# A change to a kernel

A Trainium2 kernel in raw Bass. Each change is traced through the code before it is run; then its result is given, and at the end why.

## The inputs

From the reference program:

~~~python
kernel_name = 'mk_conv_preact_d4_conv_nchw64_3fa3f0'
~~~

The reference program's inputs, by name, type and shape:

~~~text
x: float32 [32, 64, 112, 112]
L0_conv_weight: float32 [64, 64, 3, 3]
L0_conv_alpha: float32 [64, 1, 1]
L1_conv_weight: float32 [64, 64, 64, 64, 2]
L2_conv_weight: float32 [64, 64, 7, 7]
L2_conv_bias: float32 [64]
L3_conv_qkv_w: float32 [192, 64]
L3_conv_qkv_b: float32 [192]
L3_conv_proj_w: float32 [64, 64]
L3_conv_proj_b: float32 [64]
L3_conv_scale: float32 [1, 1, 64]
L3_conv_pos_enc: float32 [1, 64, 64]
L3_conv_dwc_w: float32 [8, 1, 5, 5]
L3_conv_dwc_b: float32 [8]
~~~

## The kernel

This version passes the check below. Parts that the changes do not touch are left out, as marked.

~~~python
from contextlib import ExitStack
import numpy as np
import concourse.bass as bass
from concourse import mybir
ALU = mybir.AluOpType
ACT = mybir.ActivationFunctionType
AX = mybir.AxisListType
F32 = mybir.dt.float32
F16 = mybir.dt.float16
BF16 = mybir.dt.bfloat16
P = 128
C = 64
WS = 8
HEADS = 72
H = W = 112
J = H // 2
PIX = J * W
KH = H // 2
KW = W // 2 + 1
# ... lines 20 to 22 left out
ROWS = 4
# ... lines 24 to 27 left out
def above_zero(count):
    return not isinstance(count, int) or count > 0
# ... lines 30 to 35 left out
def constants():
# ... lines 37 to 56 left out
    taps = np.zeros((P, 25, P))
# ... lines 58 to 72 left out
        for odd in range(2):
# ... lines 74 to 83 left out
def local_conv_and_forward_dft(nc, B, x, weight, alpha, cst, x1, xf):
    with ExitStack() as ctx:
        sb = lambda name, shape, dt=F32: ctx.enter_context(nc.sbuf_tensor("a_" + name, shape, dt))
        sem = lambda name: ctx.enter_context(nc.semaphore("a_" + name))
# ... lines 88 to 98 left out
        ident = sb("ident", [P, P])
# ... lines 100 to 138 left out
        def _(sp):
# ... lines 140 to 148 left out
            def turn(n):
# ... lines 150 to 154 left out
                for hp in range(2):
                    src = x1[bass.ds(n, 1)].rearrange("b hp c j w -> hp (b j) c w")[hp]
                    sp.dma_start(xh[J * hp:J * hp + J], src).then_inc(xh_in, 16)
# ... lines 158 to 189 left out
        def _(dve):
# ... lines 191 to 217 left out
            def conv(n, odd):
                if above_zero(16 * n):
                    dve.wait_ge(x1_out, 16 * n)
                for c in range(CHUNKS):
                    half, at = divmod(ROWS * c, J // 2)
                    here = slice(C * half, C * half + C)
                    dve.wait_ge(conv_done, n * CHUNKS + (c + 1))
                    for hp in range(2):
                        rows = slice(C * hp, C * hp + C)
                        ins = dve.scalar_tensor_tensor(
                            x1s[rows, ROWS * c:ROWS * c + ROWS], ps[rows, c % 3, 0:N4].rearrange("p (a w) -> p a w", a=ROWS),
                            alph[rows], xc[here, odd, 2 * at + hp:2 * (at + ROWS):2], ALU.mult, ALU.add)
                    ins.then_inc(x1_done, 1)
                dve.wait_ge(x1_done, (n + 1) * CHUNKS)
                for c in range(CHUNKS):
                    ins = dve.bn_stats(bn[:, c], x1s[:, ROWS * c:ROWS * c + ROWS].rearrange("p a w -> p (a w)"))
                ins.then_inc(conv_at, 1)
                moments(sty[:, odd], conv_at, 2 * n).then_inc(x1_stats, 1)
            def rest(n, odd):
# ... lines 237 to 241 left out
                dve.scalar_tensor_tensor(gst[:, 2:3], gst[:, 0:1], gst[:, 0:1], gst[:, 1:2],
                                         ALU.mult, ALU.subtract).then_inc(rest_at, 1)
# ... lines 244 to 246 left out
                dve.tensor_scalar(gst[:, 3:4], gst[:, 2:3], -1.0, GN_EPS, ALU.mult, ALU.add).then_inc(x1_var, 1)
# ... lines 248 to 250 left out
                dve.scalar_tensor_tensor(dc[:], gst[:, 0:1], -float(H), rstd[:], ALU.mult, ALU.mult).then_inc(x1_rstd, 1)
                dve.wait_ge(x1_rstd, n + 1)
                dve.wait_ge(dft_copied, n * GROUPS + (C // 4 + 1))
                dve.tensor_tensor(freq[0:C, 0, 0:1], freq[0:C, 0, 0:1], dc[0:C], ALU.add).then_inc(dc_done, 1)
            overlapped(dve, B, prep, conv, rest)
        @block.scalar
        def _(act):
            act.wait_ge(pads, 1)
            def prep(n, odd):
                act.wait_ge(x_mean, n + 1)
                act.activation(negm[:, odd:odd + 1], ps[:, 3, 0:1], ACT.Copy, scale=-1.0).then_inc(neg_mean, 1)
# ... lines 262 to 264 left out
                for half in range(2):
                    here, at = slice(C * half, C * half + C), J // 2 * half
                    act.activation(signs[C:P, odd, at:at + J // 2, 1:W + 1], xc[here, odd, 0:J:2], ACT.Sign,
                                   bias=negm[here, odd:odd + 1]).then_inc(signed, 1)
                    act.activation(signs[0:C, odd, at + 1:at + 1 + J // 2, 1:W + 1], xc[here, odd, 1:J:2], ACT.Sign,
                                   bias=negm[here, odd:odd + 1]).then_inc(signed, 1)
            def rest(n, odd):
                for g in range(C // 4):
                    act.wait_ge(dft_done, n * GROUPS + (g + 1))
                    act.activation(yw[0:W, :, :, 4 * g:4 * g + 4].rearrange("w r k c -> w c k r"),
                                   ps[0:W, 4 + g % 3, 0:4 * H].rearrange("w (c k r) -> w c k r", c=4, r=2),
                                   ACT.Copy).then_inc(dft_copied, 1)
# ... lines 277 to 281 left out
                for g in range(KP // 4):
                    act.wait_ge(dft_done, n * GROUPS + (C // 4 + g + 1))
                    act.activation(freq[:, 4 * g:4 * g + 4, 0:FR],
                                   ps[:, 4 + (C // 4 + g) % 3, 0:4 * FR].rearrange("p (k f) -> p k f", k=4), ACT.Copy,
                                   scale=rstd[:]).then_inc(dft_copied, 1)
            overlapped(act, B, prep, lambda n, odd: None, rest)
        @block.tensor
        def _(pe):
# ... lines 290 to 295 left out
            def prep(n, odd):
# ... lines 297 to 299 left out
                pe.matmul(ps[:, 3, 0:2], group[:], stx[:, odd], start=True, stop=True,
                          skip_group_check=True).then_inc(x_mean, 1)
            def conv(n, odd):
                pe.wait_ge(signed, 4 * (n + 1))
                for c in range(CHUNKS):
                    if above_zero(n * CHUNKS + max(c - 2, 0)):
                        pe.wait_ge(x1_done, n * CHUNKS + max(c - 2, 0))
                    for t in range(6):
                        pr, kx = divmod(t, 3)
                        ins = pe.matmul(ps[:, c % 3, 0:N4], wst[:, pr, kx].rearrange("p q o -> p (q o)"),
                                        signs[:, odd, ROWS * c + pr:ROWS * c + pr + ROWS, kx:kx + W],
                                        start=(t == 0), stop=(t == 5))
                    ins.then_inc(conv_done, 1)
            def rest(n, odd):
# ... lines 314 to 316 left out
                pe.matmul(ps[:, 7, 0:2], group[:], sty[:, odd], start=True, stop=True,
                          skip_group_check=True).then_inc(x1_group, 1)
# ... lines 319 to 326 left out
                for g in range(KP // 4):
                    pe.wait_ge(dft_copied, n * GROUPS + (C // 4 if g == 0 else C // 4 + g - 2))
                    for k in range(4 * g, 4 * g + 4):
                        for r in range(2):
                            ins = pe.matmul(ps[:, 4 + (C // 4 + g) % 3, FR * (k % 4):FR * (k % 4) + FR],
                                            yw[0:W, r, 2 * k:2 * k + 2].rearrange("w k c -> w (k c)"), fw[:, r],
                                            start=(k % 4 == 0 and r == 0), stop=(k % 4 == 3 and r == 1),
                                            skip_group_check=True)
                    ins.then_inc(dft_done, 1)
            overlapped(pe, B, prep, conv, rest)
def mix_frequencies(nc, B, weight, xf, yf):
    with ExitStack() as ctx:
        sb = lambda name, shape, dt=F32: ctx.enter_context(nc.sbuf_tensor("b_" + name, shape, dt))
        sem = lambda name: ctx.enter_context(nc.semaphore("b_" + name))
# ... lines 341 to 351 left out
        PER = min(BANK // (2 * B), 8)
# ... lines 353 to 388 left out
        def take(eng, copy, half, between):
            def body(k, odd):
                if above_zero(8 * (k - odd)):
                    eng.wait_ge(stored[odd], 8 * (k - odd))
                for g in range(GROUPS):
                    lo, hi = g * PER, min(g * PER + PER, KW)
# ... lines 395 to 424 left out
        def _(pe):
            def body(k, odd):
                pe.wait_ge(loaded[odd], 24 * (k + (2 - odd)))
                pe.wait_ge(turned, k + 1)
                for g in range(GROUPS):
                    lo, hi = g * PER, min(g * PER + PER, KW)
# ... lines 431 to 434 left out
                    for f in range(lo, hi):
                        at = 2 * B * (f - lo)
                        for r, src in ((0, xs), (1, xj)):
                            for half in range(2):
                                rows = slice(C * half, C * half + C)
                                ins = pe.matmul(ps[rows, 4 * half + g % 4, at:at + 2 * B], wt[rows, odd, :, f, r],
                                                src[rows, odd, :, f], start=(f == lo and r == 0),
                                                stop=(f == hi - 1 and r == 1), skip_group_check=True)
                                if f == hi - 1 and r == 1:
# ... lines 444 to 451 left out
Q7 = W // (2 * WS)
QTOK = Q7 * 2 * TOK
QW = W // 4
PW = QW + 2
CROWS = 8
RING = 24
NQ = CROWS * QW
PRODUCTS = (("o", 0, 2), ("o", 2, 2), ("o", 1, 2), ("a", 1, 2), ("a", 0, 2), ("a", 2, 2), ("c", 1, 2), ("c", 0, 2),
# ... lines 460 to 462 left out
PLANE = {"c": 0, "o": 3, "a": 6}
E_AT, X0_AT, X2_AT, SLOTS = 9, 7, 13, 14
HALVES = 3
FIRST_TAP = [sum(taps for _, _, taps in PRODUCTS[:p]) for p in range(len(PRODUCTS))]
# ... lines 467 to 474 stand in the diff
    with ExitStack() as ctx:
        sb = lambda name, shape, dt=F32: ctx.enter_context(nc.sbuf_tensor("w_" + name, shape, dt))
        sem = lambda name: ctx.enter_context(nc.semaphore("w_" + name))
        ps = ctx.enter_context(nc.psum_tensor("w_ps", [P, 8, BANK], F32))
        conv_w = sb("conv_w", [P, C, 49])
        parts = sb("parts", [C, C, 7, TAPS])
        taps = sb("taps", [P, 25, P])
# ... lines 482 to 488 left out
        scale = sb("scale", [P, C])
# ... lines 490 to 496 left out
        cleared, turned, put, bias_sum = sem("cleared"), sem("turned"), sem("put"), sem("bias_sum")
        soft_done, scaled_up, split, reordered = sem("soft_done"), sem("scaled_up"), sem("split"), sem("reordered")
        LOADS = [
            (to["ident"][:], cst["ident"]), (to["group"][:], cst["group"]), (to["head"][:], cst["head"]),
            (to["inv_h"][:], cst["inv_h"].rearrange("p (r h) -> p r h", r=2)), (to["inv_w"][:], cst["inv_w"]),
# ... lines 502 to 524 left out
        def _(pool):
            pool.memset(to["wst"][:], 0.0).then_inc(cleared, 1)
        @block.scalar
        def _(act):
            done = Count()
            act.wait_ge(loaded, 16 * len(LOADS))
            act.activation(soft[:], scale[:], ACT.Abs).then_inc(act_at, 1)
            act.wait_ge(act_at, done.next())
            act.activation(soft[:], soft[:], ACT.Exp, scale=-1.0).then_inc(act_at, 1)
            act.wait_ge(act_at, done.next())
            act.activation(soft[:], soft[:], ACT.Ln, bias=1.0).then_inc(soft_done, 1)
        @block.tensor
        def _(pe):
# ... lines 538 to 541 left out
            pe.transpose(ps[0:C, 7, P + C:2 * P], pw_turned[:], to["ident"][0:C, 0:C]).then_inc(turned, 1)
# ... lines 543 to 550 left out
            pe.wait_ge(put, 1)
# ... lines 552 to 555 left out
        def _(dve):
# ... lines 557 to 569 left out
            dve.tensor_scalar(conv_w[:], conv_w[:], up[:], 256.0, ALU.mult, ALU.mult).then_inc(dve_at, 1)
# ... lines 571 to 586 left out
            dve.scalar_tensor_tensor(soft[:], scale[:], 0.0, soft[:], ALU.max, ALU.add).then_inc(dve_at, 1)
# ... lines 588 to 590 left out
            dve.tensor_tensor(qkvb[:, C:2 * C], qkvb[:, C:2 * C], pos[:], ALU.add).then_inc(dve_at, 1)
# ... lines 592 to 598 left out
            for r in range(2):
                rows = slice(C * r, C * r + C)
                for k in range(2):
                    dve.tensor_tensor(to["wqkv"][rows, k], ps[0:C, 7, C * k:C * k + C], inv_sc[0:C], ALU.mult)
                dve.tensor_copy(by_place(to["wqkv"][rows, 2]), by_head(ps[0:C, 7, P:P + C]))
                ins = dve.tensor_copy(to["wproj"][rows], ps[0:C, 7, P + C:2 * P])
            ins.then_inc(put, 1)
            for ky in range(7):
# ... lines 607 to 609 left out
                for q in range(2):
                    pr, rp = divmod(ky + q, 2)
                    high = to["wst"][C * rp:C * rp + C, 0, pr, :, q]
                    dve.tensor_copy(high, got).then_inc(dve_at, 1)
                    dve.wait_ge(dve_at, done.next())
                    ins = dve.tensor_tensor(to["wst"][C * rp:C * rp + C, 1, pr, :, q], got, high, ALU.subtract)
                ins.then_inc(split, 1)
            for t in range(25):
                for d in range(WS):
                    if t == 0:
                        ins = dve.tensor_scalar(to["spread"][:, d], taps[:, t], stencil[:, d, t:t + 1], None, ALU.mult)
                    else:
                        ins = dve.scalar_tensor_tensor(to["spread"][:, d], taps[:, t], stencil[:, d, t:t + 1],
                                                       to["spread"][:, d], ALU.mult, ALU.add)
                ins.then_inc(dve_at, 1)
                dve.wait_ge(dve_at, done.next())
# ... lines 626 to 632 stand in the diff
        for odd in range(2):
            bring(2 * t + (1 + odd), 1 - odd)
            both(2 * t + (1 + odd), 1 - odd, True)
    bring(0, 0)
    both(0, 0, False)
# ... lines 638 to 641 left out
def large_conv_and_attention(nc, B, args, cst, x1, yf, out):
    with ExitStack() as keep:
        sb = lambda name, shape, dt=F32: keep.enter_context(nc.sbuf_tensor("c_" + name, shape, dt))
        ident = sb("ident", [P, P])
# ... lines 646 to 648 left out
        inv_w = sb("inv_w", [P, W])
# ... lines 650 to 659 left out
        prepare_weights(nc, args, cst, dict(
            ident=ident, group=group, head=head, inv_h=inv_h, inv_w=inv_w, wst=wst, unscale=unscale,
            cbias=cbias, wqkv=wqkv, wproj=wproj, bqk=bqk, bv=bv, epsc=epsc, spread=spread, pbias=pbias))
        sem = lambda name: keep.enter_context(nc.semaphore("c_" + name))
        ps = keep.enter_context(nc.psum_tensor("c_ps", [P, 8, BANK], F32))
        xr = sb("xr", [P, 2, J, W])
# ... lines 666 to 669 left out
        tn = sb("tn", [P, 2, SLOTS, ROWS, PW])
# ... lines 671 to 677 left out
        nrm = sb("nrm", [P, 2, 2])
# ... lines 679 to 688 left out
        inv = sb("inv", [P, 2, Q7, WS])
        att = qt[:].rearrange("p (q r d h) -> p q r d h", q=Q7, r=2, d=WS)
        att_t = att.rearrange("p q r d h -> p (q r) (d h)")
        dw = sq[:].rearrange("p r q k c -> p (r q k c)")[:, 0:QTOK].rearrange("p (d w h) -> p d w h", d=WS, h=WS)
        o2 = kvm[:].rearrange("p w q x -> p (w q x)")[:, 0:8 * W].rearrange("p (j x) -> p j x", j=8)
# ... lines 694 to 700 stand in the diff
        s = type("Semaphores", (), {n: sem(n) for n in names})
        block = keep.enter_context(nc.Block())
        spans = [(ROWS * k, min(ROWS * (k + 1), J + 3)) for k in range(NCH)]
        def ring(k):
            lo, hi = spans[k]
            at = lo % RING
            places = [(at, hi - lo)]
# ... lines 708 to 713 stand in the diff
            return xr[:, odd, CROWS * c:CROWS * c + CROWS].rearrange("p j (i r) -> p r j i", r=4)
        @block.sync
        def _(sp):
            def load_ys(n):
                if above_zero(16 * n):
                    sp.wait_ge(s.c1_done, 16 * n)
                    sp.nop(nofuse=True)
# ... lines 721 to 723 left out
            def load_x1(n, odd, a):
                sp.dma_start(xr[:, odd, 8 * a:8 * a + 8],
                             x1[bass.ds(n, 1)].rearrange("b hp c j w -> (b hp c) j w")[:, 8 * a:8 * a + 8]
                             ).then_inc(x1_in[odd], 16)
            def load_next(t, odd, a):
                p = (odd + a) % 2
                sp.wait_ge(out_done[p], (A7 * t + ((A7 * odd + a - p) // 2 + 1)) * 32)
                sp.nop(nofuse=True)
                load_x1(2 * t + (2 + odd), odd, a)
            def store(t, odd, more):
                n = 2 * t + odd
                for a in range(A7):
                    sp.wait_ge(s.xo_done, n * A7 + (a + 1))
                    sp.nop(nofuse=True)
                    for hp in range(2):
                        dst = out[bass.ds(n, 1), :, 16 * a:16 * a + 16].rearrange(
                            "b c (j hp) w -> hp (b c) j w", hp=2)[hp]
                        sp.dma_start(dst, xr[C * hp:C * hp + C, odd, 8 * a:8 * a + 8]).then_inc(out_done[(odd + a) % 2], 16)
# ... lines 742 to 760 left out
                sp.wait_ge(out_done[p], B // 2 * (A7 * 32))
        @block.tensor
        def _(pe):
            at = [0]
            pe.wait_ge(s.ones, 1)
# ... lines 766 to 780 stand in the diff
                            pe.wait_ge(s.t_taken, NT * (chunk - 1) + 1)
                        elif c and p % 2 == 0:
# ... lines 783 to 794 stand in the diff
            def stats(count, which):
                pe.wait_ge(s.stats_done, count + 1)
                if above_zero(count):
                    pe.wait_ge(s.rstd_done, count)
                pe.matmul(ps[:, STAT_BANK[which], 0:2], group[:], st[:], start=True, stop=True).then_inc(s.grouped, 1)
            def bring(n, odd):
                row = (n - 1) * A7
                if above_zero(row):
                    numerator(row - 1)
                pe.wait_ge(s.ys_in, 32 * (n + 1))
                if above_zero(n):
# ... lines 806 to 814 stand in the diff
                        pe.nop(nofuse=True)
                    for o in range(4 * g, 4 * g + 4):
                        for r in range(2):
                            ins = pe.matmul(ps[64 * r:64 * r + 64, CONV_BANKS[g % 4], H * (o % 4):H * (o % 4) + H],
                                            ys[0:120, o, 0:FP:2], inv_h[0:120, r],
                                            start=(o % 4 == 0), stop=(o % 4 == 3), skip_group_check=True)
# ... lines 821 to 826 left out
                for g in range(CHUNKS):
                    pe.wait_ge(s.x2_done, n * CHUNKS + max(g - 3, 0))
                    for j in range(4 * g, 4 * g + 4):
                        ins = pe.matmul(ps[:, CONV_BANKS[g % 4], W * (j % 4):W * (j % 4) + W],
                                        z[:, 2 * j:2 * j + 2].rearrange("p h c -> p (h c)"), inv_w[:],
                                        start=(j % 4 == 0), stop=(j % 4 == 3), skip_group_check=True)
                    ins.then_inc(s.c2_done, 1)
                if above_zero(n):
                    project(row, 0)
                    if above_zero(row):
# ... lines 837 to 844 stand in the diff
                    if above_zero(l):
                        pe.wait_ge(s.qt_taken, l)
                else:
                    pe.wait_ge(s.qk_taken, 4 * l + g)
                for q in range(2 * g, min(2 * g + 2, Q7)):
                    for r in range(2):
                        rows = slice(C * r, C * r + C)
                        ins = pe.matmul(ps[:, 2 + r, 3 * C * (q % 2):3 * C * (q % 2) + 3 * C],
                                        xn[rows, 2 * q:2 * q + 2].rearrange("p w t -> p (w t)"),
                                        wqkv[rows].rearrange("p k c -> p (k c)"),
                                        start=(q % 2 == 0), stop=(q % 2 == 1 or q == Q7 - 1), skip_group_check=True)
                ins.then_inc(s.qkv_done, 1)
            def numerator(l):
                pe.wait_ge(s.kvm_done, 2 * l + 2)
                pe.nop(nofuse=True)
                for q in range(Q7):
                    for w in range(2):
                        for r in range(2):
                            rows = slice(C * r, C * r + C)
                            ins = pe.matmul(ps[TOK * w:TOK * w + TOK, 4 + r, HEADS * q:HEADS * q + HEADS],
                                            qt[rows, P * q + TOK * w:P * q + TOK * w + TOK], kvm[rows, w, q],
                                            start=(q == 0), stop=(q == Q7 - 1), skip_group_check=True)
                ins.then_inc(s.num_done, 1)
            def turn_back(l):
                pe.wait_ge(s.att_done, l + 1)
                for q in range(Q7):
                    ins = pe.transpose(ps[:, 4 + q // 4, P * (q % 4):P * (q % 4) + P],
                                       att[:, q].rearrange("p r d h -> p (r d h)"), ident[:])
                ins.then_inc(s.turned_back, 1)
            def give_back(l):
                pe.wait_ge(s.back_taken, l + 1)
                pe.nop(nofuse=True)
                for y in range(2):
                    for r in range(2):
                        rows = slice(C * r, C * r + C)
                        ins = pe.matmul(ps[C * y:C * y + C, 4 + r, 0:N4], wproj[rows],
                                        att_t[rows].rearrange("p w (y x) -> p y w x", y=WS)[:, 4 * y:4 * y + 4],
                                        start=True, stop=True, skip_group_check=True)
                ins.then_inc(s.proj_done, 1)
            def attend(l, a, conv):
                pieces = PIECES if a else FIRST_PIECES
                if a:
                    project(l, 0)
                    numerator(l - 1)
                    for g in range(1, 4):
                        conv(pieces[g - 1])
                        project(l, g)
                    conv(pieces[3])
# ... lines 893 to 898 stand in the diff
                    ins = pe.transpose(ps[:, 2 + q // 4, P * (q % 4):P * (q % 4) + P],
                                       cube[:, q, 0].rearrange("p r c -> p (r c)"), ident[:])
                ins.then_inc(s.qt_done, 1)
                pe.wait_ge(s.qk_taken, 4 * l + 4)
                if above_zero(l):
                    pe.wait_ge(s.o2_done, l)
                for d in range(WS):
                    ins = pe.matmul(ps[:, 4 + d // 4, 112 * (d % 4):112 * (d % 4) + 112], spread[:, d],
                                    v[:, d].rearrange("p w h -> p (w h)"),
                                    start=(d % 4 == 0), stop=(d % 4 == 3), skip_group_check=True)
                ins.then_inc(s.dwc_done, 1)
                conv(pieces[6])
                pe.wait_ge(s.dw_taken, l + 1)
                pe.wait_ge(s.scaled, l + 1)
                pe.nop(nofuse=True)
                for w in range(2):
                    rows = slice(TOK * w, TOK * w + TOK)
                    for q in range(Q7):
                        for r in range(2):
                            ins = pe.matmul(ps[C * r:C * r + C, 4 + w, HEADS * q:HEADS * q + HEADS],
                                            cube[rows, q, 1, r], v[rows, :, 2 * q + r],
                                            start=(q == 0), stop=(q == Q7 - 1), skip_group_check=True)
                    ins.then_inc(s.kv_done, 1)
                conv(CONV_MMS)
# ... lines 923 to 929 left out
            def last(n, odd):
                row = (n - 1) * A7
                numerator(row - 1)
                turn_back(row - 1)
# ... lines 934 to 940 stand in the diff
                numerator(row + A7 - 1)
                turn_back(row + A7 - 1)
                give_back(row + A7 - 1)
            image_steps(pe, B, bring, both, last)
        @block.scalar
        def _(act):
            def deviation(count):
                act.wait_ge(s.var_done, count + 1)
                act.activation(gst[:, 3:4], gst[:, 3:4], ACT.Sqrt).then_inc(s.std_done, 1)
            def bring(n, odd):
                if above_zero(n * A7):
# ... lines 952 to 960 stand in the diff
                                   ps[:, CONV_BANKS[g % 4], 0:4 * H].rearrange("p (o h) -> p o h", o=4), ACT.Copy
                                   ).then_inc(s.c1_taken, 1)
                if above_zero(n):
                    deviation(2 * n - 1)
# ... lines 965 to 992 stand in the diff
                    return
                act.wait_ge(s.padded, n * NCH + (k + 1))
                if k >= 6:
                    act.wait_ge(s.prod_done, (n * A7 + ((k - 6) // 2 + 1)) * NP)
                for at, rows in ring(k):
                    ins = act.activation(xp[:, 0, :, at:at + rows].rearrange("p k j w -> p k (j w)"),
                                         tn[:, k % 2, 0:9, 0:rows].rearrange("p k j w -> p k (j w)"), ACT.Copy)
                ins.then_inc(s.hi_done, 1)
            def window_rows(l, a, odd):
                if above_zero(4 * l):
                    act.wait_ge(s.qkv_done, 4 * l)
                for wr in range(2):
                    for hp in range(2):
                        ins = act.activation(
                            xn[C * wr:C * wr + C].rearrange("p w (j hp x) -> p hp j w x", hp=2, x=WS)[:, hp],
                            xr[C * hp:C * hp + C, odd, 8 * a + 4 * wr:8 * a + 4 * wr + 4].rearrange(
                                "p j (w x) -> p j w x", x=WS),
                            ACT.Identity, scale=nrm[C * hp:C * hp + C, 1, 0:1], bias=nrm[C * hp:C * hp + C, 1, 1:2])
                ins.then_inc(s.xn_done, 1)
            def take_b(n, c, first):
                chunk = n * A7 + c
                act.wait_ge(s.prod_done, NP * chunk + (2 if first else 4))
                if above_zero(chunk):
                    act.wait_ge(s.x3_done, chunk)
                if first:
                    act.activation(bs[:, 0:2].rearrange("p f x -> p (f x)"), sums(c, 0, 2), ACT.Identity, scale=unscale[:]
                                   ).then_inc(s.b_taken, 2)
                else:
                    act.activation(bs[:, 2], sums(c, 2), ACT.Identity, scale=unscale[:], bias=cbias[:]
                                   ).then_inc(s.b_taken, 1)
            def turned(l):
                act.wait_ge(s.turned_back, l + 1)
                act.activation(att_t.rearrange("p w t -> p (w t)"),
                               ps[:, 4:6].rearrange("p b x -> p (b x)")[:, 0:QTOK], ACT.Copy).then_inc(s.back_taken, 1)
            def give(l):
# ... lines 1028 to 1030 left out
                for y in range(2):
                    for hp in range(2):
                        ins = act.activation(
                            o2[C * hp:C * hp + C].rearrange("p (r b j) x -> p b r j x", r=2, b=2)[:, y],
                            ps[C * y:C * y + C, 4:6, 0:N4].rearrange("p r (j hp x) -> p hp r j x", hp=2, x=W)[:, hp],
                            ACT.Identity, bias=pbias[C * y:C * y + C])
# ... lines 1037 to 1043 stand in the diff
                if above_zero(l):
# ... lines 1045 to 1050 stand in the diff
                conv(False)
                act.wait_ge(s.q3_done, l + 1)
                act.wait_ge(s.k3_done, l + 1)
                act.wait_ge(s.s2_done, l + 1)
                act.activation(sq[:], cube[:].rearrange("p q k r c -> p r q k c"), ACT.Square).then_inc(s.u6_done, 1)
# ... lines 1056 to 1063 left out
                act.activation(qt[:], ps[:, 2:4].rearrange("p b x -> p (b x)")[:, 0:QTOK], ACT.Copy
# ... lines 1065 to 1067 left out
                act.activation(dw[:, :].rearrange("p (b d) w h -> p b (d w h)", b=2), ps[:, 4:6, 0:QTOK // 2], ACT.Copy
                               ).then_inc(s.dw_taken, 1)
                high(1)
            def both(n, odd, attention):
                if attention:
                    for a in range(A7):
                        attend((n - 1) * A7 + a, a, 1 - odd,
                               lambda first: take_b(n, a, first),
                               lambda: [padded_chunk(n, odd, EARLY + 2 * a + k) for k in range(2)],
                               lambda k: high_part(n, EARLY + 2 * a + k))
# ... lines 1078 to 1084 left out
            def last(n, odd):
# ... lines 1086 to 1088 left out
                if above_zero(2 * n):
                    act.wait_ge(s.rstd_done, 2 * n)
# ... lines 1091 to 1097 left out
        def _(dve):
            dve.wait_ge(s.ones, 1)
            def norm(which, count, bn):
# ... lines 1101 to 1111 left out
                dve.scalar_tensor_tensor(gst[:, 2:3], gst[:, 0:1], gst[:, 0:1], gst[:, 1:2],
                                         ALU.mult, ALU.subtract).then_inc(s.bn_at, 1)
                dve.wait_ge(s.bn_at, count * 4 + 3)
                dve.tensor_scalar(gst[:, 3:4], gst[:, 2:3], -1.0, GN_EPS, ALU.mult, ALU.add).then_inc(s.var_done, 1)
                dve.wait_ge(s.std_done, count + 1)
                dve.reciprocal(nrm[:, which, 0:1], gst[:, 3:4]).then_inc(s.bn_at, 1)
                dve.wait_ge(s.bn_at, count * 4 + 4)
                dve.scalar_tensor_tensor(nrm[:, which, 1:2], gst[:, 0:1], -1.0, nrm[:, which, 0:1],
                                         ALU.mult, ALU.mult).then_inc(s.rstd_done, 1)
            def bring(n, odd):
                if above_zero(n):
                    if above_zero((n - 1) * A7):
                        dve.wait_ge(s.xn_done, (n - 1) * A7)
# ... lines 1125 to 1131 left out
                for c in range(CHUNKS):
                    dve.wait_ge(s.c2_done, n * CHUNKS + (c + 1))
                    here = xr[:, odd, ROWS * c:ROWS * c + ROWS].rearrange("p a w -> p (a w)")
                    dve.tensor_tensor(here, ps[:, CONV_BANKS[c % 4], 0:N4], here, ALU.add).then_inc(s.x2_done, 1)
                    if c:
                        x2_stats(n, odd, c - 1)
                x2_stats(n, odd, CHUNKS - 1)
# ... lines 1139 to 1159 stand in the diff
                             ).then_inc(s.x2_stats, 1)
            def differ(n, k):
                if k >= NCH:
                    return
                lo, hi = spans[k]
                e = tn[:, k % 2, E_AT:E_AT + 3, 0:hi - lo]
                o = tn[:, k % 2, PLANE["o"]:PLANE["o"] + 3, 0:hi - lo, 1:PW]
                a = tn[:, k % 2, PLANE["a"]:PLANE["a"] + 3, 0:hi - lo, 0:PW - 1]
                c = tn[:, k % 2, PLANE["c"]:PLANE["c"] + 3, 0:hi - lo, 0:PW - 1]
                dve.wait_ge(s.differed, n * NCH + (k + 1))
                dve.tensor_tensor(a, e[:, :, :, 0:PW - 1], o, ALU.subtract)
                dve.tensor_tensor(c, e[:, :, :, 1:PW], o, ALU.subtract).then_inc(s.padded, 1)
            def low_part(n, k):
                if k >= NCH:
                    return
                dve.wait_ge(s.hi_done, n * NCH + (k + 1))
                for at, rows in ring(k):
                    ins = dve.tensor_tensor(xp[:, 1, :, at:at + rows].rearrange("p k j w -> p k (j w)"),
                                            tn[:, k % 2, 0:9, 0:rows].rearrange("p k j w -> p k (j w)"),
                                            xp[:, 0, :, at:at + rows].rearrange("p k j w -> p k (j w)"), ALU.subtract)
                ins.then_inc(s.lo_done, 1)
            def take_t(n, odd, c, p):
                chunk = n * A7 + c
                kind, f, _ = PRODUCTS[p]
                dve.wait_ge(s.prod_done, NP * chunk + min(2 * (p // 2) + 2, NP))
                if f == 1:
                    here = sm[:, int(kind == "c")]
                    if kind == "a":
                        dve.wait_ge(s.b_taken, NB * (chunk + 1))
                    if above_zero(chunk):
                        dve.wait_ge(s.x3_done, chunk)
# ... lines 1191 to 1195 left out
                ins.then_inc(s.t_taken, 1)
            def x3_stats(n, odd, c):
                dve.wait_ge(s.x3_done, n * A7 + (c + 1))
# ... lines 1199 to 1201 left out
            def take_qkv(l, g):
                q, n = 2 * g, min(2, Q7 - 2 * g)
                got = ps[:, 2:4, 0:3 * C * n].rearrange("p r (q x) -> p r q x", q=n)
                dve.wait_ge(s.qkv_done, 4 * l + (g + 1))
                dve.tensor_tensor(qk[:, :, q:q + n].rearrange("p r q k c -> p r q (k c)"), got[:, :, :, 0:2 * C],
                                  bqk[:].rearrange("p k c -> p (k c)").unsqueeze(1).unsqueeze(1).to_broadcast(
                                      [P, 2, n, 2 * C]), ALU.add)
                for r in range(2):
                    ins = dve.tensor_tensor(
                        v[:, 0:WS, 2 * q + r:2 * q + 2 * n:2].rearrange("p d q h -> p q d h"),
                        got[:, r, :, 2 * C:3 * C].rearrange("p q (d h) -> p q d h", h=WS),
                        bv[:].rearrange("p (d h) -> p d h", h=WS).unsqueeze(1).to_broadcast([P, n, WS, WS]),
                        ALU.add)
                ins.then_inc(s.qk_taken, 1)
            def relu(l):
                dve.wait_ge(s.qk_taken, 4 * l + 4)
                flat = qk[:].rearrange("p r q k c -> p (r q k) c")
                dve.scalar_tensor_tensor(flat, flat, 0.0, epsc[:].unsqueeze(1).to_broadcast([P, 4 * Q7, C]),
                                         ALU.max, ALU.add).then_inc(s.u_done, 1)
            def divide(l):
                num = ps[:, 4:6, 0:HEADS * Q7].rearrange("p r (q x) -> p r q x", q=Q7)
                dve.wait_ge(s.num_done, l + 1)
                for r in range(2):
                    ins = dve.scalar_tensor_tensor(
                        inv[:, r], fac[:, Q7 * r:Q7 * r + Q7, 0].unsqueeze(2).to_broadcast([P, Q7, WS]), TOK * EPS,
                        num[:, r, :, C:HEADS], ALU.mult, ALU.add)
# ... lines 1228 to 1230 left out
            def multiply(l):
# ... lines 1232 to 1235 left out
                for r in range(2):
                    ins = dve.tensor_tensor(att[:, :, r], num[:, r, :, 0:C].rearrange("p q (d h) -> p q d h", h=WS),
                                            inv[:, r].unsqueeze(2).to_broadcast([P, Q7, WS, WS]), ALU.mult)
                ins.then_inc(s.mul_done, 1)
            def add_depthwise(l):
                dve.wait_ge(s.mul_done, l + 1)
                dve.wait_ge(s.dw_taken, l + 1)
                here = att.rearrange("p q r d h -> p d (q r) h")
                dve.tensor_tensor(here, dw, here, ALU.add).then_inc(s.att_done, 1)
            def attend(l, a, conv, conv_before, pad, stats):
# ... lines 1246 to 1260 stand in the diff
                keys = cube[:, :, 1].rearrange("p q r c -> p r q c")
                dve.wait_ge(s.u2_done, l + 1)
                dve.tensor_reduce(sums(s2), squares(sq), AX.X, ALU.add).then_inc(s.s2_done, 1)
                stats()
                conv(3)
                dve.wait_ge(s.u6_done, l + 1)
                dve.tensor_reduce(sums(s6), squares(sq), AX.X, ALU.add).then_inc(s.s6_done, 1)
# ... lines 1268 to 1271 left out
                dve.tensor_tensor(fac[:, :, 0], fac[:, :, 0], s6[:, :, 0], ALU.mult)
                dve.tensor_tensor(fac[:, :, 1], fac[:, :, 1], s2[:, :, 1], ALU.mult).then_inc(s.ratio_done, 1)
                pad("low", 0)
                dve.wait_ge(s.f_done, l + 1)
                dve.tensor_tensor(keys, keys, fac[:, :, 1].rearrange("p (r q) -> p r q", r=2).unsqueeze(3).to_broadcast(
                    [P, 2, Q7, C]), ALU.mult).then_inc(s.scaled, 1)
                conv(4)
                conv(5)
                pad("differ", 1)
# ... lines 1281 to 1283 left out
                for w in range(2):
                    dve.wait_ge(s.kv_done, 2 * l + (w + 1))
                    dve.tensor_tensor(kvm[:, w], ps[:, 4 + w, 0:HEADS * Q7].rearrange("p (q x) -> p q x", q=Q7),
                                      head[:].unsqueeze(1).to_broadcast([P, Q7, HEADS]), ALU.mult).then_inc(s.kvm_done, 1)
# ... lines 1288 to 1310 left out
            def last(n, odd):
# ... lines 1312 to 1318 left out
                for g in range(4):
                    take_qkv(row, g)
# ... lines 1321 to 1328 left out
        def _(pool):
            pool.memset(tn[:], 0.0)
            pool.memset(ys[:], 0.0).then_inc(s.zeros, 1)
            pool.memset(v[:, WS], 1.0).then_inc(s.ones, 1)
            def bring(n, odd):
                if above_zero((n - 1) * A7):
                    add_out(n * A7 - (A7 + 1), A7 - 1, odd)
                for k in range(EARLY):
                    differ(n, k)
            def differ(n, k):
                if k >= NCH:
                    return
                lo, hi = spans[k]
# ... lines 1342 to 1347 stand in the diff
                pool.tensor_tensor(at(PLANE["o"])[:, :, 1:PW], at(X2_AT)[:, :, 0:PW - 1], at(PLANE["o"] + 1)[:, :, 1:PW],
                                   ALU.subtract)
                pool.tensor_tensor(at(PLANE["o"] + 2)[:, :, 1:1 + QW], at(X0_AT)[:, :, 1:1 + QW],
                                   at(PLANE["o"] + 1)[:, :, 1:1 + QW], ALU.subtract).then_inc(s.differed, 1)
            def add_conv(n, odd, c, half):
                chunk = n * A7 + c
                here = phases(xr, odd, c)[:, 2 * half:2 * half + 2]
                apart = lambda t: t.rearrange("p (j i) -> p j i", j=CROWS)
                pool.wait_ge(s.t_taken, NT * chunk + HALVES * (half + 1))
                pool.nop(nofuse=True)
                pool.tensor_tensor(here, apart(sm[:, half]).unsqueeze(1).to_broadcast([P, 2, CROWS, QW]), here, ALU.add
                                   ).then_inc(s.added, 1)
                pool.wait_ge(s.added, 2 * chunk + (half + 1))
                pool.nop(nofuse=True)
                ins = pool.tensor_tensor(here, bs[:, 0:2].rearrange("p f (j i) -> p f j i", j=CROWS), here, ALU.add)
                if half:
                    ins.then_inc(s.x3_done, 1)
            def add_out(l, a, odd):
                pool.wait_ge(s.o2_done, l + 1)
                pool.nop(nofuse=True)
                here = xr[:, odd, 8 * a:8 * a + 8]
                pool.tensor_tensor(here, o2, here, ALU.add).then_inc(s.xo_done, 1)
            def attend(l, a, odd, conv, conv_before, pad):
                pad()
                conv_before()
                pool.wait_ge(s.u2_done, l + 1)
                pool.nop(nofuse=True)
# ... lines 1375 to 1432 left out
~~~

## The check

Each version is built for the chip and then run in the instruction-level simulator with its race detector on. The run must end, and the outputs must be finite and agree with the reference within bounds. A version can fail by a data race, a semaphore race, a deadlock, NaN or inf, wrong values, a read of memory that it has not written, or a refusal by the build. The simulator fills memory that was never written with NaN and refuses most reads of bytes that still belong to an earlier tile. The race detector takes semaphore waits and drains, with what follows from them, as order. Queue order serves between TensorE's matmuls and transposes, except in the row-tile case below; on another engine it does not order a compute instruction's write after an earlier compute instruction's read, whatever the distance. It also counts as data races, when nothing orders them, two engines on one PSUM bank and 32-partition quadrant, reads included; two matmuls from different row tiles of one tiling mode into one bank and quadrant; and two Pool instructions in which different Q7 cores both read or both write the same 16 partitions, the cores being counted from each operand's start partition. A wait on an engine's compute instruction covers its earlier compute instructions. Most reads of SBUF or PSUM bytes last written under another tensor's name are refused, padding included.

## Change 1, to the kernel above

~~~diff
--- before.py
+++ after.py
@@ -467,8 +467,11 @@
 TAPS = sum(taps for _, _, taps in PRODUCTS)
 CONV_MMS = TAPS * 4 * 3
 NP = len(PRODUCTS)
+ORDER = [(p, i) for p in range(NP) for i in range(12 * PRODUCTS[p][2])]
+FIRST_ORDER = sorted(ORDER, key=lambda o: o[0] < NP - 1 and o[1] >= 3 * PRODUCTS[o[0]][2] or 2 * (o[0] == NP - 1))
 NB, NT = HALVES, NP - HALVES
 EARLY = 4
+HALF_ROWS = ((slice(0, C), slice(C, P), 2), (slice(C, P), slice(0, C), 1))
 NCH = 15
 EPS = 1e-6
 def prepare_weights(nc, args, cst, to):
@@ -626,7 +629,7 @@
             dve.wait_ge(bias_sum, 1)
             dve.tensor_tensor(to["pbias"][:], ps[:, 7, 0:1], pb[:], ALU.add)
 PIECES = (14, 26, 38, 52, 72, 112, 188)
-FIRST_PIECES = (0, 0, 0, 0, 0, 100, 188)
+FIRST_PIECES = (0, 40, 0, 64, 0, 150, 188)
 STAT_BANK = (4, 2)
 def image_steps(eng, images, bring, both, last):
     def step(t):
@@ -694,7 +697,7 @@
         x1_in = [sem("x1_in0"), sem("x1_in1")]
         out_done = [sem("out_done0"), sem("out_done1")]
         names = """ys_in zeros c1_done c1_taken c2_done differed padded x2_done bn_at stats_done grouped var_done std_done
-            rstd_done normed hi_done lo_done prod_done b_taken t_taken added x3_done xn_done qkv_done qk_taken
+            rstd_done normed normed_low hi_done lo_done prod_done b_taken t_taken added x3_done xn_done qkv_done qk_taken
             u_done u2_done s2_done q3_done k3_done u6_done s6_done ratio_at ratio_done f_done scaled dwc_done qt_done qt_taken
             kv_done kvm_done num_done den_done inv_done ones x2_stats mul_done att_done turned_back back_taken
             proj_done o2_done xo_done dw_taken bn3_done""".split()
@@ -708,6 +711,10 @@
             if lo and at == 0:
                 places.append((RING, 3))
             return places
+        def pad_put(k):
+            return tn[:, k % 2, PLANE["o"] + 1:SLOTS:X0_AT - PLANE["o"] - 1, :, 1:1 + QW]
+        def pad_get(odd):
+            return xr[:, odd].rearrange("p j (i r) -> p r j i", r=4)
         def sums(c, p, n=1):
             return ps[:, CONV_BANKS[(GROUPS * c + p // 2) % 4], NQ * (p % 2):NQ * (p % 2) + NQ * n]
         def phases(xr, odd, c):
@@ -766,15 +773,14 @@
             def conv_some(n, upto):
                 while at[0] < upto:
                     c, i = divmod(at[0], CONV_MMS)
-                    p = max(q for q in range(NP) if 12 * FIRST_TAP[q] <= i)
+                    p, i = FIRST_ORDER[i] if c == 0 else ORDER[i]
                     kind, f, taps = PRODUCTS[p]
-                    i -= 12 * FIRST_TAP[p]
                     t, part = divmod(i, 3)
                     pr, k = divmod(t, taps)
                     chunk = n * A7 + c
                     if i == 0:
                         if p == 0:
-                            pe.wait_ge(s.lo_done, n * NCH + min(2 * c + 3, NCH))
+                            pe.wait_ge(s.lo_done, n * NCH + (2 if c == 0 else min(2 * c + 3, NCH)))
                         if p == 8:
                             pe.wait_ge(s.b_taken, NB * chunk + 2)
                         elif c and p == 0:
@@ -783,12 +789,14 @@
                             pe.wait_ge(s.t_taken, NT * (chunk - 1) + min(p + 1, NT))
                         elif p == 0 and above_zero(n):
                             pe.wait_ge(s.t_taken, NT * chunk)
+                    elif c == 0 and p == 0 and i == 3 * taps:
+                        pe.wait_ge(s.lo_done, n * NCH + 3)
                     ws, xs = ((0, 0), (0, 1), (1, 0))[part]
                     row = CROWS * c % RING + pr
                     col = k + (kind == "o")
                     ins = pe.matmul(sums(c, p), wst[:, ws, pr, FIRST_TAP[p] + k].rearrange("p q o -> p (q o)"),
                                     xp[:, xs, PLANE[kind] + f, row:row + CROWS, col:col + QW],
-                                    start=(i == 0), stop=(i == 12 * taps - 1), skip_group_check=True)
+                                    start=(i == 0 and p % 2 == 0), stop=(i == 12 * taps - 1), skip_group_check=True)
                     if i == 12 * taps - 1:
                         ins.then_inc(s.prod_done, 1)
                     at[0] += 1
@@ -806,9 +814,9 @@
                     pe.wait_ge(s.t_taken, n * (A7 * NT))
                 for g in range(16):
                     if above_zero(row):
-                        if g == 4:
+                        if g == 9:
                             turn_back(row - 1)
-                        if g == 8:
+                        if g == 13:
                             give_back(row - 1)
                     if g >= 4:
                         pe.wait_ge(s.c1_taken, n * 16 + (g - 3))
@@ -837,8 +845,7 @@
                         pe.wait_ge(s.o2_done, row)
                 stats(2 * n, 0)
                 if above_zero(n):
-                    for g in range(1, 4):
-                        project(row, g)
+                    project(row, 1)
             def project(l, g):
                 if g == 0:
                     pe.wait_ge(s.xn_done, l + 1)
@@ -893,6 +900,11 @@
                     turn_back(l - 1)
                     conv(pieces[4])
                     give_back(l - 1)
+                else:
+                    conv(pieces[1])
+                    project(l, 2)
+                    conv(pieces[3])
+                    project(l, 3)
                 conv(pieces[5])
                 pe.wait_ge(s.q3_done, l + 1)
                 for q in range(Q7):
@@ -934,7 +946,7 @@
                 give_back(row - 1)
                 pe.wait_ge(s.qt_taken, row)
                 stats(2 * n - 1, 1)
-                for g in range(4):
+                for g in range(2):
                     project(row, g)
                 for a in range(A7):
                     attend(row + a, a, lambda k: None)
@@ -952,9 +964,9 @@
                     act.wait_ge(s.prod_done, n * (A7 * NP))
                 for g in range(16):
                     if above_zero((n - 1) * A7):
-                        if g == 4:
+                        if g == 9:
                             turned(n * A7 - (A7 + 1))
-                        if g == 8:
+                        if g == 13:
                             give(n * A7 - (A7 + 1))
                     act.wait_ge(s.c1_done, n * 16 + (g + 1))
                     act.activation(z[:, :, 4 * g:4 * g + 4].rearrange("p h o -> p o h"),
@@ -965,28 +977,38 @@
                     if above_zero(2 * n):
                         act.wait_ge(s.rstd_done, 2 * n)
                     window_rows((n - 1) * A7, 0, 1 - odd)
+                if above_zero(n * NCH - 1):
+                    act.wait_ge(s.lo_done, n * NCH - 1)
+                zero_rows(odd, 0, HALF_ROWS)
                 deviation(2 * n)
                 act.wait_ge(s.rstd_done, 2 * n + 1)
-                for k in range(EARLY):
-                    padded_chunk(n, odd, k)
-                    if k:
-                        high_part(n, k - 1)
-                high_part(n, EARLY - 1)
+                padded_chunk(n, odd, 0)
+                padded_chunk(n, odd, 1)
+                high_part(n, 0)
+                high_part(n, 1)
+                padded_chunk(n, odd, 2)
+                padded_chunk(n, odd, 3)
+                high_part(n, 2)
+                high_part(n, 3)
+            def zero_rows(odd, k, halves):
+                lo, hi = spans[k]
+                for to, of, first in halves:
+                    a, b = max(lo, first), min(hi, J + first)
+                    for row in [*range(lo, a), *range(b, hi)]:
+                        act.activation(pad_put(k)[to, :, row - lo:row - lo + 1], pad_get(odd)[of, :, 0:1], ACT.Copy, scale=0.0)
             def padded_chunk(n, odd, k):
                 if k >= NCH:
                     return
                 lo, hi = spans[k]
                 if above_zero(n * NCH + (k - 1)):
                     act.wait_ge(s.lo_done, n * NCH + (k - 1))
-                O1 = PLANE["o"] + 1
-                put = tn[:, k % 2, O1:SLOTS:X0_AT - O1, :, 1:1 + QW]
-                get = xr[:, odd].rearrange("p j (i r) -> p r j i", r=4)
-                for to, of, first in ((slice(0, C), slice(C, P), 2), (slice(C, P), slice(0, C), 1)):
+                halves = HALF_ROWS[0:1] if k < EARLY else HALF_ROWS
+                if k:
+                    zero_rows(odd, k, halves)
+                for to, of, first in halves:
                     a, b = max(lo, first), min(hi, J + first)
-                    for row in [*range(lo, a), *range(b, hi)]:
-                        act.activation(put[to, :, row - lo:row - lo + 1], get[of, :, 0:1], ACT.Copy, scale=0.0)
-                    ins = act.activation(put[to, :, a - lo:b - lo], get[of, :, a - first:b - first], ACT.Identity,
-                                         scale=nrm[of, 0, 0:1], bias=nrm[of, 0, 1:2])
+                    ins = act.activation(pad_put(k)[to, :, a - lo:b - lo], pad_get(odd)[of, :, a - first:b - first],
+                                         ACT.Identity, scale=nrm[of, 0, 0:1], bias=nrm[of, 0, 1:2])
                 ins.then_inc(s.normed, 1)
             def high_part(n, k):
                 if k >= NCH:
@@ -1037,7 +1059,6 @@
                 ins.then_inc(s.o2_done, 1)
             def attend(l, a, odd, conv, pad, high):
                 pad()
-                conv(True)
                 if a:
                     turned(l - 1)
                 act.wait_ge(s.u_done, l + 1)
@@ -1045,6 +1066,7 @@
                     act.wait_ge(s.s6_done, l)
                     act.wait_ge(s.att_done, l)
                 act.activation(sq[:], qk[:], ACT.Square).then_inc(s.u2_done, 1)
+                conv(True)
                 if a:
                     give(l - 1)
                 high(0)
@@ -1139,21 +1161,37 @@
                 dve.wait_ge(s.x2_stats, (n + 1) * CHUNKS)
                 norm(0, 2 * n, bn2)
                 row = (n - 1) * A7
+                qkv = lambda g: take_qkv(row, g) if above_zero(n) else None
+                padded_low(n, odd, 0)
+                padded_low(n, odd, 1)
+                qkv(0)
+                differ(n, 0)
+                differ(n, 1)
+                low_part(n, 0)
+                padded_low(n, odd, 2)
+                low_part(n, 1)
+                padded_low(n, odd, 3)
+                qkv(1)
+                differ(n, 2)
+                low_part(n, 2)
+                qkv(2)
+                differ(n, 3)
+                low_part(n, 3)
+                qkv(3)
                 if above_zero(n):
-                    take_qkv(row, 0)
-                    take_qkv(row, 1)
-                differ(n, 0)
-                if above_zero(n):
-                    take_qkv(row, 2)
-                low_part(n, 0)
-                differ(n, 1)
-                if above_zero(n):
-                    take_qkv(row, 3)
                     relu(row)
-                low_part(n, 1)
-                for k in range(2, EARLY):
-                    differ(n, k)
-                    low_part(n, k)
+            def padded_low(n, odd, k):
+                lo, hi = spans[k]
+                to, of, first = HALF_ROWS[1]
+                a, b = max(lo, first), min(hi, J + first)
+                if k < 2:
+                    dve.wait_ge(s.rstd_done, 2 * n + 1)
+                    if above_zero(n * NCH - 1 + k):
+                        dve.wait_ge(s.lo_done, n * NCH - 1 + k)
+                else:
+                    dve.wait_ge(s.lo_done, n * NCH + (k - 1))
+                dve.tensor_scalar(pad_put(k)[to, :, a - lo:b - lo], pad_get(odd)[of, :, a - first:b - first],
+                                  nrm[of, 0, 0:1], nrm[of, 0, 1:2], ALU.mult, ALU.add).then_inc(s.normed_low, 1)
             def x2_stats(n, odd, c):
                 dve.wait_ge(s.x2_done, n * CHUNKS + (c + 1))
                 dve.bn_stats(bn2[:, c], xr[:, odd, ROWS * c:ROWS * c + ROWS].rearrange("p a w -> p (a w)")
@@ -1246,15 +1284,15 @@
                 if a:
                     take_qkv(l, 0)
                     divide(l - 1)
+                    conv_before(6)
+                    conv_before(7)
                     take_qkv(l, 1)
+                    conv_before(8)
                     multiply(l - 1)
                     take_qkv(l, 2)
                     add_depthwise(l - 1)
                     take_qkv(l, 3)
                     relu(l)
-                conv_before(6)
-                conv_before(7)
-                conv_before(8)
                 pad("differ", 0)
                 squares = lambda t: t[:].rearrange("p r q k c -> p (r q k) c")
                 sums = lambda t: t[:].rearrange("p w k -> p (w k)")
@@ -1342,6 +1380,9 @@
                 at = lambda slot: tn[:, k % 2, slot, 0:hi - lo]
                 pool.wait_ge(s.normed, n * NCH + (k + 1))
                 pool.nop(nofuse=True)
+                if k < EARLY:
+                    pool.wait_ge(s.normed_low, n * EARLY + (k + 1))
+                    pool.nop(nofuse=True)
                 pool.tensor_tensor(tn[:, k % 2, E_AT:E_AT + 3:2, 0:hi - lo, 1:1 + QW],
                                    tn[:, k % 2, X0_AT:SLOTS:X2_AT - X0_AT, 0:hi - lo, 1:1 + QW],
                                    at(E_AT + 1)[:, :, 1:1 + QW].unsqueeze(1).to_broadcast([P, 2, hi - lo, QW]), ALU.subtract)
~~~

### Trace

1. The hunks, in order.
   - ORDER and FIRST_ORDER: the matmul order of a chunk. HALF_ROWS: the two partition halves with their `first` offsets.
   - FIRST_PIECES: how far the convolution runs at each point of `attend` when a is 0.
   - `names`: new semaphore `normed_low`.
   - `pad_put`, `pad_get`: views of `tn` and `xr`.
   - PE `conv_some`: order, `lo_done` waits, `start` flag on CONV_BANKS.
   - PE `bring`: `turn_back`/`give_back` at g 9 and 13; only `project(row, 1)` is kept, and projects 2 and 3 move to `attend`; `last` likewise.
   - ACT `bring`: `turned`/`give` at 9 and 13, `zero_rows` ahead of `deviation(2 * n)`, new chunk order. `padded_chunk` keeps one half for k below 4. `conv(True)` moves after the Square.
   - DVE `bring`: `padded_low`, new order of `take_qkv`, `differ`, `low_part`; `conv_before` moves in `attend`.
   - Pool `differ`: extra wait on `normed_low`.

2. FIRST_ORDER. For p below NP-1 the key is 0 while i is below 3 * taps and 1 after; the last product has key 2. With NT = NP - 3 and p up to 8, all pr = 0 matmuls of p 0..7 come first, then the rest, then p = 8. Two products share a bank at columns 0 and 224 (NQ = 8 * 28). Does the interleave destroy a partial sum? Under the old flag, p = 1 with `start` would clear the bits of p = 0 while it is open. The new `start=(i == 0 and p % 2 == 0)` clears once per bank. The Trainium skill's PSUM page says a matmul without `first_mm` overwrites where the bit is clear, so the odd product's first matmul overwrites its own columns. It has no other columns, and the even product always begins first.

3. Waits of the first chunk. Position 0 waits `n * NCH + 2`: pr = 0 reads xp rows 0..7, which are spans (0,4) and (4,8). At p = 0, i = 3 * taps the wait is `n * NCH + 3`: pr up to 3 reads rows 0..10, and span 2 ends at row 12. Every later matmul follows that one in the PE queue. `prod_done` still counts p 0, 1, ..., 8 in order, since the completing matmuls keep that order.

4. Could PE, DVE and ACT block each other in `bring` at n = 1? PE runs project 0, stats, project 1, then conv(40), project 2, conv(64), project 3. DVE runs padded_low 0 and 1, qkv 0, differ 0 and 1, low 0, padded_low 2, low 1, padded_low 3, qkv 1, differ 2, low 2, qkv 2, differ 3, low 3, qkv 3. conv(40) needs low 1; project 2 needs `qk_taken` 4l+2, from qkv 1, after low 1; conv(64) needs low 2, which precedes qkv 2. ACT runs padded 0, 1, high 0, 1, padded 2 (needs low 0), padded 3 (needs low 1), high 2, 3. low 1 needs only `hi_done` +2. No cycle appears.

5. ACT's `conv(True)` now follows a wait on `u_done`, which needs project 3. For a = 0, PE reaches project 3 after conv(64), and p = 8, the one waiting on `b_taken`, comes after every other product. This adds no cycle on the printed lines.

6. `padded_low`: output `pad_put(k)[to]` on partitions 64..127, input on 0..63, scalars `nrm[of, 0, 0:1]` and `nrm[of, 0, 1:2]`, both F32 and on the input's quadrant. One tensor input, so the two-input hazard does not arise. `normed_low` rises by four per image, and Pool waits `n * EARLY + (k + 1)`: 1..4, then 5..8. For k = 2 and 3 the waits on `lo_done` +1 and +2 are met by DVE's own low 0 and low 1, already issued.

7. `zero_rows(odd, 0, HALF_ROWS)` in ACT `bring`. It writes `pad_put(0)`, i.e. slot `tn[:, 0]`. Is the previous image's chunk 14, also slot 0, finished when only `lo_done` n * NCH - 1 is awaited? ACT has waited `prod_done` n * (A7 * NP); chunk c = 6 of PE waited `lo_done` min(15, 15), so low 14 is covered. The Pool memset of `tn` at n = 0 is covered as well: PE starts with `pe.wait_ge(s.ones, 1)`, a later Pool instruction, and ACT waits `c1_done`.

8. What it reads. Spans[0] is (0, 4). For first = 2, a = 2, so rows 0 and 1 are zeroed; for first = 1, row 0. Each instruction is `act.activation(pad_put(k)[...], pad_get(odd)[of, :, 0:1], ACT.Copy, scale=0.0)`: although the scale is 0, it reads row 0 of `xr[:, odd]` on 64 partitions. Who writes that row? SP's `load_x1` by DMA, signalling `x1_in[odd]`, and then DVE in place: `here = xr[:, odd, ROWS * c:...]`, `dve.tensor_tensor(here, ps[...], here, ALU.add).then_inc(s.x2_done, 1)`, for c = 0 covering rows 0..3.

9. Which wait orders ACT after those? Formerly these reads sat inside `padded_chunk`, after `act.wait_ge(s.rstd_done, 2 * n + 1)`, which comes from DVE's norm after all x2 writes. Now they come before both `deviation(2 * n)` and that wait. At n = 0 ACT's whole path is: `c1_done` 1..16, sixteen copies to z, no block under `above_zero(n)`, and no wait under `above_zero(n * NCH - 1)` because that is -1. `c1_done` comes from PE, whose c1 matmuls read ys and inv_h; PE's `x2_done` waits come in the later c2 loop. No printed edge joins ACT to `x1_in` or `x2_done`.

10. Could the order run the other way, with DVE's write after ACT's read? DVE at c = 0 waits `c2_done` 1; PE's c2 can depend on ACT only through `c1_taken`, incremented before `zero_rows`. ACT's next increment is `std_done`, which DVE awaits only in `norm`, after the x2 loop. So neither order is held: DVE writes rows 0..3 of `xr[:, 0]` from c2 group 0, about when ACT, just done with its sixteenth copy, reads row 0.

11. Do later images mend it? At n = 1, ACT also waits `rstd_done` 2n and runs `window_rows` on parity 1 - odd. The 2n-th increment is the second norm of the previous image; it does not cover this image's x2 writes, since those are followed by increment 2n + 1. `lo_done` n * NCH - 1 concerns the previous image too.

12. Is NaN the first failure instead? The DMA may well have landed by then; that depends on timing. The missing order does not.

13. Forecast: the reordering of matmuls and the semaphore counts hold, while the hoisted `zero_rows` reads `xr[:, odd]` row 0 with no order against the DVE's in-place add and the x1 load. The access is present at the first image, so a data race should be reported there.

Verdict before the run: it fails with a data race (chance of passing: 8 in 100).

### Result

The version failed with a data race.

~~~text
RaceCondition: Single-core race (core 0)
READ(c_xr) without proper synchronization with prior op WRITE(c_xr) that updates c_x1_in0 to 16, but this READ only waited on c_x1_in0 >= 0. The prior op is SDMA packets on HWDGE queue of SP (qSPDynamicHW) engines 0,1,2,3,4,5,6,7,8,9,10,11,12,13,14,15 (#257 on engine 0).
Prior Instruction I-5228 :  SP DMACopy out=[dt.float32@c_xr_set:[[12544, 128], [1, 896]]] in=[dt.float32@x1_set:[[6272, 128], [1, 896]]] queue=qSPDynamicHW mode=Copy oob_is_err=True cce_op=AluOpType.bypass single_packet=False ant_dge_precooked=True  update:S[c_x1_in0]+=16
Current Instruction I-21313 : ACT Activation out=[dt.float32@c_tn_set+481:[[3360, 64], [360, 4], [1, 28]]] in=[dt.float32@c_xr_set+802816:[[12544, 64], [1, 4], [4, 28]], 0, 0, 0] func=ActivationFunctionType.Copy 
~~~

## Trying a fix

Steps 8 and 9 found it: I-21313 is the hoisted `zero_rows` reading row 0 of `c_xr`, and I-5228 is SP's load, whose `c_x1_in0` increment to 16 no wait covers. Reading `ident`, prepared earlier, removes the dependence and keeps the early zeroing.

~~~diff
--- before.py
+++ after.py
@@ -996,5 +996,7 @@
                     a, b = max(lo, first), min(hi, J + first)
                     for row in [*range(lo, a), *range(b, hi)]:
-                        act.activation(pad_put(k)[to, :, row - lo:row - lo + 1], pad_get(odd)[of, :, 0:1], ACT.Copy, scale=0.0)
+                        act.activation(pad_put(k)[to, :, row - lo:row - lo + 1],
+                                       ident[of, 0:4 * QW].rearrange("p (r i) -> p r i", r=4).unsqueeze(2),
+                                       ACT.Copy, scale=0.0)
             def padded_chunk(n, odd, k):
                 if k >= NCH:
~~~

The zeroing no longer touches `xr`, so neither the load nor the in-place add can race with it. `ident` is finite, and its 112 columns give the same 4 by 1 by 28 shape. No semaphore count changes. The remaining risks are the access pattern and a second fault in the reordered waits or `padded_low`, which the first race may have hidden; the printed orders look sound. Chance of passing: 80 in 100.

The patched version passed the check.

The run confirms that the patched version is clean in the simulator; it was not run on a chip. The patch cures the fault, since the read of `xr` is gone, also for the last chunk's rows, and adds no wait. It keeps the early zeroing and leaves `odd` unused inside `zero_rows`. Moving the call below the `rstd_done` wait would likely serve too, at the cost of the hoist; that was not run.

## Why change 1 failed

The deciding rule is that a read needs a wait that covers the SP DMA which wrote its bytes. It comes from the message; the Trainium skill's DMA page agrees that the completion semaphore is the order to rely on. Before the change the `rstd_done` wait stood ahead of these reads. Chip harm is unclear: finite stale bytes times zero give zero, but a stale NaN or infinity could spoil the padding.

The trace in hindsight. The forecast was right. Step 9 decided it: "No printed edge joins ACT to `x1_in` or `x2_done`". The message confirms the `x1_in` half; the pair with DVE's in-place add, also named in steps 8 to 10, is likely but not named. Step 10's "about when ACT" is a guess at timing, and step 12 rightly left NaN open: the race was reported first. Step 2's "clears once per bank" is not exact: `sums` takes bank index `p // 2` modulo 4, so p = 8 shares the bank of p = 0 and its `start` clears that bank again. This is harmless, since p = 8 first waits until `b_taken` shows that products 0 and 1 were taken. Steps 4 and 5 judged the new order by printed lines only, with parts of ACT's and DVE's `attend` left out. The patched version keeps the matmul order, the `normed_low` counts and the `bring` order examined in steps 2 to 7, so in the simulator those doubts close; nothing about the chip follows.

To carry over. When an instruction is hoisted above a wait, list its inputs as well as its outputs: an activation with `scale=0.0` still reads its operand, and that read must be ordered after the writes of its operand, by semaphore waits and drains, with what follows from them.
